# A change to a kernel

A Trainium2 kernel in raw Bass. Each change is traced through the code before it is run; then its result is given, and at the end why.

## The inputs

From the reference program:

~~~python
kernel_name = 'mk_adaln_d2_jaxref_r8_cc6af1'
~~~

The reference program's inputs, by name, type and shape:

~~~text
L0_attn_x: float32 [16, 256, 128]
L0_attn_Wq: float32 [128, 128]
L0_attn_Wk: float32 [128, 64]
L0_attn_Wv: float32 [128, 64]
L0_attn_Wo: float32 [128, 128]
L0_attn_head_scales: float32 [8]
L0_attn_head_dirs: float32 [8, 3]
L0_ffn_ln1_w: float32 [128]
L0_ffn_ln2_w: float32 [128]
L0_ffn_Wq: float32 [128, 128]
L0_ffn_Wk: float32 [128, 32]
L0_ffn_Wv: float32 [128, 32]
L0_ffn_Wo: float32 [128, 128]
L0_ffn_Wr: float32 [128, 8]
L0_ffn_Wg: float32 [8, 128, 256]
L0_ffn_Wu: float32 [8, 128, 256]
L0_ffn_Wd: float32 [8, 256, 128]
L0_c: float32 [16, 128]
L0_wmod: float32 [128, 768]
L1_attn_Wq: float32 [128, 128]
L1_attn_Wk: float32 [128, 128]
L1_attn_Wv: float32 [128, 128]
L1_attn_Wo: float32 [128, 128]
L1_ffn_Wr: float32 [128, 8]
L1_ffn_W1: float32 [8, 128, 512]
L1_ffn_W2: float32 [8, 512, 128]
L1_c: float32 [16, 128]
L1_wmod: float32 [128, 768]
~~~

## The kernel

This version passes the check below. Parts that the changes do not touch are left out, as marked.

~~~python
from contextlib import ExitStack
import numpy as np
import concourse.bass as bass
from concourse import mybir
ALU = mybir.AluOpType
ACT = mybir.ActivationFunctionType
F32 = mybir.dt.float32
F32R = mybir.dt.float32r
BF16 = mybir.dt.bfloat16
I32 = mybir.dt.int32
AX_X = mybir.AxisListType.X
P = 128
D = 128
S = 256
# ... lines 15 to 25 left out
class Attn:
    def __init__(self, index, layer, mod, heads, kv, causal, window, scale):
        self.index = index
# ... lines 29 to 35 left out
        self.scale = scale
# ... lines 37 to 41 left out
        self.first = NB * index
    def q_cols(self):
        return 384 if self.causal else 512
CFGS = [
# ... lines 46 to 49 left out
GROUPS = 4
# ... lines 51 to 67 left out
def select_constants():
    out = np.zeros((P, 3, 4, GROUPS, P), np.float32)
    for c in CFGS:
        for g in range(GROUPS):
# ... lines 72 to 80 left out
def max_place_constant():
    out = np.zeros((P, 2, GROUPS, P), np.float32)
    for c in CFGS[0:2]:
# ... lines 84 to 88 left out
def strip_constants():
    out = np.zeros((P, 2, 1 + 4 * 17), np.float32)
    for c in CFGS[0:2]:
# ... lines 92 to 97 left out
def expert_constants():
    out = np.zeros((P, 6, 8), np.float32)
# ... lines 100 to 103 left out
def adaln_two_layers(nc, a, out):
    with ExitStack() as ctx:
# ... lines 106 to 109 left out
        def sem(name):
            return ctx.enter_context(nc.semaphore(name))
# ... lines 112 to 115 left out
        ps_work = psum("ps_work", [P, 512])
        work = (ps_work[:], ps_four[:, 3, :])
        x_all = sb("x_all", [P, NB * BLK, D])
        res_all = sb("res_all", [P, NB * BLK, D])
        res_words = res_all[:].rearrange("p a d -> p (a d)")
        squares = res_words[:, 0:7 * P].rearrange("p (n m) -> p n m", n=7)
        ident_sb = sb("ident", [P, P])
        ident = ident_sb[:]
        ident_bf = sb("ident_bf", [P, P], BF16)
        masks = sb("masks", [P, 4, P], BF16)
        upper_ones = sb("upper_ones", [P, 2, P], BF16)
        rope = sb("rope", [P, 4, S])
        select = sb("select", [P, 4, GROUPS, P], F32R)
        max_place = sb("max_place", [P, 2, GROUPS, P], F32R)
        strips = sb("strips", [P, 2, 1 + 4 * 17])
        mod_t = sb("mod_t", [P, 2, 2, NB])
        expert_c = sb("expert_c", [P, 6, 8])
        half_neg = sb("half_neg", [P, 2])
        eps = sb("eps", [P, 2])
        one = sb("one", [P, 1])
        ln_w = sb("ln_w", [P, 2])
        silu_c = sb("silu_c", [P, 2, NB])
        c_rows = res_words[0:NB, 7 * P:9 * P].rearrange("p (n m) -> p n m", n=2)
        wmod = sb("wmod", [P, 2, 6 * D])
        wq = sb("wq", [P, 3, 2, D])
        kv_cols = [c.kv * c.hd for c in CFGS]
        wk_all = sb("wk_all", [P, 2 * sum(kv_cols)])
        wv_all = sb("wv_all", [P, sum(kv_cols)])
        wk = [wk_all[:, 2 * sum(kv_cols[:i]):2 * sum(kv_cols[:i + 1])].rearrange("p (t m) -> p t m", t=2)
              for i in range(3)]
        wv = [wv_all[:, sum(kv_cols[:i]):sum(kv_cols[:i + 1])] for i in range(3)]
        wo = sb("wo", [P, 3, D])
        dirs = sb("dirs", [8, 4])
        dir_rows = res_words[0:8, 9 * P:11 * P].rearrange("p (n m) -> p n m", n=2)
        dir_mix = sb("dir_mix", [P, D])
        wr = sb("wr", [P, 2, 8])
        wgu = sb("wgu", [P, 2, E0, F0])
        wg, wu = wgu[:, 0], wgu[:, 1]
# ... lines 154 to 167 left out
        h_t = h_both[:, 1]
# ... lines 169 to 171 left out
        q_st = sb("q_st", [P, RING, GROUPS, S], F32R)
        k_st = sb("k_st", [P, RING, GROUPS, S], F32R)
        v_all = sb("v_all", [P, RING * BLK * 16 * 9])
        v_tok = [v_all[:, 0:RING * BLK * c.kv * (c.hd + 1)].rearrange(
            "p (r k h e) -> p r k h e", r=RING, k=BLK, h=c.kv) for c in CFGS]
        row_max = sb("row_max", [P, 2, 3, 16])
        max_t = sb("max_t", [P, 2, S], F32R)
        attn_f32 = sb("attn_f32", [P, 4, 2, 512])
        probs = attn_f32[:, 0:2].rearrange("p a b c -> p (a b) c")
        o_strips = attn_f32[:, 2]
        recip = sb("recip", [P, 2, BLK * 16])
        o_both = sb("o_both", [P, 2, 2, S])
# ... lines 184 to 190 stand in the diff
        logits = rope_b[:].rearrange("p a s -> p (a s)")[:, 0:NB * BLK * 8].rearrange("p (k e) -> p k e", e=8)
        rt = mod[:].rearrange("p r a d -> p (r a d)").rearrange("p (n k e) -> p n k e", n=6, e=8)
        rt1 = sb("rt1", [P, 12, NB * BLK])
        one_hot = sb("one_hot", [P, NB * BLK, 8], BF16)
        slot_put = sb("slot_put", [P, NB * BLK], I32)
        slot_get = sb("slot_get", [P, NB * BLK], I32)
        weight_t = sb("weight_t", [P, 4, 8])
# ... lines 198 to 203 left out
        w1 = w12[:, 0:2 * F1].rearrange("p (s f) -> p s f", s=2)
        w2 = w12[:, 2 * F1:].rearrange("p (s f d) -> p s f d", s=2, f=F1 // P)
        rows_e = tanh_g.rearrange("p s (k d) -> p s k d", d=D)
        rows_t = gated
        hid_t = wgu[:].rearrange("p a e f -> p (a e f)").rearrange("p (s f t) -> p s f t", s=2, f=F1 // P)
        y_rows = act_t.rearrange("p s (k d) -> p s k d", d=D)
        y_all = attn_f32[:].rearrange("p a b (c d) -> p (a b c) d", d=D)
# ... lines 211 to 222 stand in the diff
        pro_pe = sem("pro_pe")
        pro_act = sem("pro_act")
        x_done = sem("x_done")
        res_done = sem("res_done")
        c_bcast_done = sem("c_bcast_done")
        mod_mm = sem("mod_mm")
        mod_out = sem("mod_out")
# ... lines 230 to 234 left out
        mv_done = sem("mv_done")
        var_done = sem("var_done")
# ... lines 237 to 245 left out
        ht_out = sem("ht_out")
# ... lines 247 to 258 left out
        sel_mm = sem("sel_mm")
# ... lines 260 to 297 left out
        rt_ht_out = sem("rt_ht_out")
# ... lines 299 to 322 left out
        ffn_mm = sem("ffn_mm")
        ffn_out = sem("ffn_out")
        ffn_store = [sem("ffn_store0"), sem("ffn_store1")]
        gathered = sem("gathered")
        y_gated = sem("y_gated")
        final_done = sem("final_done")
# ... lines 329 to 344 stand in the diff
            (wq[:, 2, 0, :], a["L1_attn_WqT"]), (wk[2][:, 0, :], a["L1_attn_WkT"]),
            (wv[2], a["L1_attn_WvT"]), (wo[:, 2, :], a["L1_attn_WoT"]),
            (wr[:, 0, :], a["L0_ffn_Wr"]), (wr[:, 1, :], a["L1_ffn_Wr"]),
            (wg, a["L0_ffn_Wg"].rearrange("e d f -> d e f")),
# ... lines 349 to 355 stand in the diff
        POST = ["combine", "ot", "y"]
        MAXIMA = ["rows", "place0", "place1"]
        BANK = {"mod": 0, "combine": 1, "ot": 0, "ht": 1, "y": 0, "q": 1, "k": 0, "qd": 1, "v": 0,
                "sel0": 1, "sel1": 0, "sel2": 1, "sel3": 0, "rows": 1, "place0": 0, "place1": 1}
        def slots(c, with_post, with_prep, with_next):
            prep = [n for n in PREP if n != "qd" or c.index == 0]
# ... lines 362 to 380 left out
        def at_least(eng, semaphore, value):
            if not isinstance(value, int) or value > 0:
                eng.wait_ge(semaphore, value)
        def n_of(c, b):
            return b + c.first
        def pairs_until(c, b):
            if isinstance(b, int) and b < 0:
# ... lines 388 to 398 left out
        def heads_until(c, b):
            if isinstance(b, int) and b < 0:
                return HEADS_BEFORE[c.index]
            return (b + 1) * c.heads + HEADS_BEFORE[c.index]
        def v_in_work(c):
            return work[BANK["v"]][:, 0:S].rearrange("p (k c) -> p k c", k=BLK)[:, :, 0:c.kv * c.hd].rearrange(
                "p k (h e) -> p k h e", e=c.hd)
        def flags(b):
            if not isinstance(b, int):
# ... lines 408 to 410 left out
        def block_of(x, i):
            return x[:, bass.ds(i, 1), :].rearrange("p o d -> p (o d)")
# ... lines 413 to 418 left out
        def sp_tail(sp):
            def load(e, s):
                at_least(sp, ffn_mm, e - 1)
                at_least(sp, xt_mm, e - 1)
                sp.dma_start(w1[:, s, :], a["L1_ffn_W1"][bass.ds(e, 1), :, :].rearrange("o d f -> d (o f)")
                             ).then_inc(ffn_load[s], 16)
                sp.dma_start(w2[:, s], a["L1_ffn_W2"][bass.ds(e, 1), :, :].rearrange("o (c p) d -> p (o c) d", p=P)
                             ).then_inc(ffn_load[s], 16)
                sp.dma_start(rows_e[:, s].rearrange("p k d -> p (k d)"),
                             slots_dram[bass.ds(e * CAP, CAP), :].rearrange("(p k) d -> p (k d)", p=P)
                             ).then_inc(ffn_load[s], 16)
            def store(e, s):
                sp.wait_ge(ffn_out, e + 1)
                sp.dma_start(y_dram[bass.ds(e * CAP, CAP), :].rearrange("(p k) d -> p (k d)", p=P),
                             y_rows[:, s].rearrange("p k d -> p (k d)")).then_inc(ffn_store[s], 16)
            sp.wait_ge(values_mm, heads_until(CFGS[2], NB - 1))
            sp.wait_ge(scattered, 16 * NB * BLK)
            load(0, 0)
            load(1, 1)
            with sp.Fori(0, E1 // 2 - 1) as g:
# ... lines 439 to 443 left out
            def put(b):
                sp.wait_ge(final_done, b + 1)
                sp.dma_start(OUT[:, bass.ds(b * BLK, BLK), :], x_all[:, bass.ds(b * BLK, BLK), :]
                             ).then_inc(out_store, 16)
            with sp.Fori(0, NB) as b:
                put(b)
            sp.wait_ge(out_store, 16 * NB)
# ... lines 451 to 471 left out
        def pool_moe(pool):
            pool_route(pool, 0)
            def chunk(t, s):
                pool.wait_ge(moe_gated, t + 1)
                xs = x_all[:, bass.ds(t * 4, 4), :]
# ... lines 477 to 480 left out
        def pool_route1(pool):
# ... lines 482 to 485 left out
            for k in range(NB * BLK):
                nc.gpsimd.indirect_dma_start(slots_dram[:], bass.IndirectOffsetOnAxis(ap=slot_put[:, k:k + 1], axis=0),
# ... lines 488 to 490 left out
            for k in range(NB * BLK):
                nc.gpsimd.indirect_dma_start(y_all[:, k, :], None, y_dram[:],
                                             bass.IndirectOffsetOnAxis(ap=slot_get[:, k:k + 1], axis=0)
                                             ).then_inc(gathered, 16)
        def act_prologue(act):
            act.wait_ge(pro_pe, 1)
            nc.scalar.activation(rt[:, 0, 0:2 * NB // 8, :].rearrange("p a b -> p (a b)"), ps_work[:, 0:2 * NB],
                                 ACT.Exp, scale=-1.0).then_inc(pro_act, 1)
        def act_route(act, layer):
            def entry(b, r2):
# ... lines 501 to 505 left out
                if layer == 0 and isinstance(b, int) and b == 0:
                    act.wait_ge(y_out, 2 * NB)
                if layer == 1 and isinstance(b, int) and b == 0:
                    act.wait_ge(y_out, 3 * NB)
                nc.scalar.copy(mod[:, r2].rearrange("p a d -> p (a d)"), ps_work[:, 0:3 * D]).then_inc(rt_mod_out, 1)
                if layer == 0:
                    act.wait_ge(res_done, b + 1)
                    at_least(act, rt_ht_mm, n - 1)
                    for k in range(BLK):
                        last = nc.scalar.activation(hn_tok[:, r2, k, :], block_of(res_all, b * BLK + k),
                                                    ACT.Square, scale=RSQRT_D, accum_out=ssq[:, r2, k:k + 1])
                    last.then_inc(rt_ssq, 1)
# ... lines 518 to 526 stand in the diff
                               ps_out[:, 0:BLK * 8].rearrange("p (k e) -> p k e", e=8)).then_inc(rt_logit, 1)
            entries(act, entry)
            act.wait_ge(rt_diff, layer + 1)
            nc.scalar.activation(rt[:, 1], rt[:, 0], ACT.Exp).then_inc(rt_exp, 1)
        def act_moe(act):
            act_route(act, 0)
            def chunk(t):
                for u in range(2 * E0):
# ... lines 535 to 537 left out
                    nc.scalar.activation(tanh_g[:, u % 2, :], ps_four[:, 2 * (u % 2), :], ACT.Tanh,
                                         scale=0.5).then_inc(tanh_done, 1)
# ... lines 540 to 542 left out
        def act_route1(act):
            act_route(act, 1)
            def expert(e, s):
                act.wait_ge(xt_mm, e + 1)
                at_least(act, up_mm, 4 * e - 4)
                nc.scalar.copy(rows_t[:, s, :], ps_work[:]).then_inc(xt_out, 1)
                for f in range(F1 // P):
                    act.wait_ge(up_mm, 4 * e + f + 1)
                    at_least(act, ffn_mm, e - 1)
                    nc.scalar.activation(hid_t[:, s, f, :], ps_four[:, f, :], ACT.Relu
                                         ).then_inc(relu_done, 1)
            for e in range(2):
                expert(e, e)
            with act.Fori(0, E1 // 2 - 1) as g:
                for s in range(2):
# ... lines 558 to 564 stand in the diff
                                    dirs[:, 0:3].unsqueeze(1).to_broadcast([8, 8, 3]), ALU.mult).then_inc(pro_dve, 1)
            dve.wait_ge(pro_dve, 2)
            nc.vector.tensor_scalar(dir_rows[:, 1, :], dir_rows[:, 0, :], dirs[:, 3:4], None,
                                    ALU.mult).then_inc(pro_dve, 1)
            dve.wait_ge(pro_act, 1)
            e = rt[:, 0, 0:2 * NB // 8, :].rearrange("p a b -> p (a b)")
            nc.vector.tensor_scalar(e, e, 1.0, None, ALU.add).then_inc(pro_dve, 1)
            dve.wait_ge(pro_dve, 4)
            nc.vector.reciprocal(e, e).then_inc(pro_dve, 1)
            dve.wait_ge(pro_dve, 5)
            nc.vector.tensor_tensor(silu_c[:].rearrange("p l b -> p (l b)"), ps_work[:, 0:2 * NB], e,
                                    ALU.mult).then_inc(pro_dve, 1)
            dve.wait_ge(pro_dve, 6)
            dve.wait_ge(pro_pe, 2)
            nc.vector.scalar_tensor_tensor(dir_mix[:], ident, 0.25, ps_work[:, P:2 * P], ALU.mult,
                                           ALU.add).then_inc(pro_dve, 1)
            dve.wait_ge(pro_pe, 3)
# ... lines 582 to 588 stand in the diff
                n = layer * NB + b
                if layer == 1:
                    dve.wait_ge(x_done, NB + b + 1)
                    for k in range(BLK):
                        last = nc.vector.bn_stats(stats6[:, r2, k, :], block_of(x_all, b * BLK + k))
                    last.then_inc(rt_stats, 1)
                    dve.wait_ge(rt_stats, b + 1)
                    at_least(dve, rt_mod_mm, n - 1)
                    if isinstance(b, int) and b < 2:
                        dve.wait_ge(mod_mm, (3 if layer else 2) * NB)
                    nc.vector.tensor_copy(c_bcast[:, r2, :], silu_c[:, layer, bass.ds(b, 1)].to_broadcast([P, P])
# ... lines 600 to 603 left out
                else:
                    at_least(dve, rt_mod_mm, n - 1)
                    if isinstance(b, int) and b < 2:
                        dve.wait_ge(mod_mm, (3 if layer else 2) * NB)
                    nc.vector.tensor_copy(c_bcast[:, r2, :], silu_c[:, layer, bass.ds(b, 1)].to_broadcast([P, P])
# ... lines 609 to 624 left out
                else:
                    for k in range(BLK):
                        last = nc.vector.tensor_scalar(hn_tok[:, r2, k, :], block_of(x_all, b * BLK + k),
# ... lines 628 to 644 left out
            index_down = expert_c[:, 0:1, :].to_broadcast(shape)
# ... lines 646 to 674 left out
            src, dst = 3, 4
            shift = 1
            while shift < n:
                link(nc.vector.tensor_copy(rt[:, dst, 0:shift], rt[:, src, 0:shift]))
                link(nc.vector.tensor_tensor(rt[:, dst, shift:], rt[:, src, shift:], rt[:, src, 0:n - shift], ALU.add))
                src, dst = dst, src
                shift *= 2
            link(nc.vector.tensor_tensor(rt[:, src], rt[:, src], counts, ALU.subtract))
            link(nc.vector.tensor_tensor(rt[:, src], rt[:, src], earlier, ALU.add))
            link(nc.vector.tensor_tensor(rt[:, src], rt[:, src], rt[:, 2], ALU.mult))
            link(nc.vector.tensor_reduce(rt1[:, 6, :], rt[:, src], AX_X, ALU.add))
            link(nc.vector.tensor_tensor(rt[:, 5], rt[:, 2], expert_c[:, 1:2, :].to_broadcast(shape), ALU.mult))
            link(nc.vector.tensor_reduce(rt1[:, 7, :], rt[:, 5], AX_X, ALU.add))
            token = expert_c[:, 2:6, :].rearrange("p a b -> p (a b)")
# ... lines 689 to 695 left out
        def dve_moe(dve):
            dve_route(dve, 0)
            def chunk(t, s):
# ... lines 699 to 724 left out
                nc.vector.tensor_copy(weight_t[:], rt[:, 2, bass.ds(t * 4, 4), :]).then_inc(weight_done, 1)
# ... lines 726 to 733 left out
                nc.vector.tensor_tensor(moe_y[:, s], acc[:], res_all[:, bass.ds(t * 4, 4), :], ALU.add
# ... lines 735 to 739 left out
                for k in range(2):
                    ins = nc.vector.tensor_tensor(moe_y[:, s, 2 * k:2 * k + 2, :], moe_y[:, s, 2 * k:2 * k + 2, :],
                                                  gates_all[:, bass.ds(t * 2 + k, 1), :].to_broadcast([P, BLK, D]),
# ... lines 743 to 749 left out
        def dve_route1(dve):
            dve_route(dve, 1)
            def expert(e, s):
                dve.wait_ge(ffn_mm, e + 1)
                if not isinstance(e, int) or e >= 2:
# ... lines 755 to 762 left out
            for b in range(NB):
                for k in range(BLK):
                    j = b * BLK + k
                    last = nc.vector.scalar_tensor_tensor(y_all[:, j, :], y_all[:, j, :], rt1[:, 3, j:j + 1],
                                                          gates_all[:, b, :], ALU.mult, ALU.mult)
                last.then_inc(y_gated, 1)
                dve.wait_ge(y_gated, b + 1)
# ... lines 770 to 776 stand in the diff
            last.then_inc(pro_pe, 1)
            pe.wait_ge(pro_dve, 6)
            nc.tensor.matmul(ps_work[:, P:2 * P], dir_rows[:, 0, :], dir_rows[:, 1, :], start=True, stop=True
                             ).then_inc(pro_pe, 1)
            pe.wait_ge(pro_dve, 7)
            for layer in range(2):
                for k in range(2):
                    last = nc.tensor.matmul(ps_work[:, (2 * layer + k) * NB:(2 * layer + k + 1) * NB],
                                            wmod[:, layer, k * D:(k + 1) * D], silu_c[:, layer, :],
# ... lines 786 to 793 stand in the diff
                n = layer * NB + b
                pe.wait_ge(rt_bcast, n + 1)
                if isinstance(b, int) and b == 0:
                    pe.wait_ge(y_out, (3 if layer else 2) * NB)
                at_least(pe, rt_ht_out, n)
                nc.tensor.matmul(ps_work[:, 0:3 * D], c_bcast[:, r2, :], wmod[:, layer, 3 * D:6 * D],
                                 start=True, stop=True).then_inc(rt_mod_mm, 1)
# ... lines 801 to 805 left out
                for k in range(BLK):
                    src = hn_tok[:, r2, k, :] if layer == 0 else h_tok[:, r2, k, :]
                    last = nc.tensor.transpose(ps_work[:, k * P:(k + 1) * P], src, ident)
                last.then_inc(rt_ht_mm, 1)
                pe.wait_ge(rt_ht_out, n + 1)
                at_least(pe, rt_logit, n)
                if isinstance(b, int) and b == 0:
                    pe.wait_ge(o_done, (3 if layer else 2) * NB)
                for k in range(BLK):
                    lhs = h_t[:, r2, k * P:(k + 1) * P]
                    last = nc.tensor.matmul(ps_out[:, k * 8:(k + 1) * 8], lhs, wr[:, layer, :], start=True, stop=True)
# ... lines 817 to 823 stand in the diff
                def up(u):
                    n = t * 2 * E0 + u
                    e, f = u // 2, u % 2
                    at_least(pe, act_done, n - 1)
                    for i, w in enumerate((wg, wu)):
                        last = nc.tensor.matmul(ps_four[:, 2 * f + i, :], w[:, e, f * P:(f + 1) * P], x_t,
# ... lines 830 to 850 left out
        def pe_route1(pe):
            pe_route(pe, 1)
            pe.wait_ge(rt_onehot, 1)
            pe.wait_ge(max_done, HEADS_BEFORE[2] + NB * CFGS[2].heads)
            hot = one_hot[:].rearrange("p k e -> p (k e)")
            n = NB * BLK * 8
            nc.tensor.matmul(ps_max[:, 0, 0:n], upper_ones[:, 0, :], hot, start=True, stop=True)
            nc.tensor.matmul(ps_max[:, 1, 0:n], upper_ones[:, 1, :], hot, start=True, stop=True).then_inc(rt_rank_mm, 1)
            def expert(e, s):
                pe.wait_ge(ffn_load[s], 24 * (e - s) + 48)
                at_least(pe, xt_out, e)
                for k in range(4):
                    last = nc.tensor.transpose(ps_work[:, k * P:(k + 1) * P], rows_e[:, s, k, :], ident)
# ... lines 864 to 875 left out
                last.then_inc(ffn_mm, 1)
            pe.wait_ge(routed, 1)
            for e in range(2):
                expert(e, e)
            with pe.Fori(0, E1 // 2 - 1) as g:
                for s in range(2):
# ... lines 882 to 902 stand in the diff
            sp_tail(sp)
        @block.gpsimd
        def _(pool):
            def ones_column(c):
                if c.index > 0:
                    pool.wait_ge(values_mm, HEADS_BEFORE[c.index])
                v = v_all[:, 0:RING * BLK * c.kv * (c.hd + 1)].rearrange("p (n e) -> p n e", e=c.hd + 1)
                nc.gpsimd.memset(v[:, :, c.hd:c.hd + 1], 1.0).then_inc(ones_ready, 1)
            nc.gpsimd.memset(zeros, 0.0).then_inc(zeros_ready, 1)
            nc.gpsimd.memset(half_neg[:], -0.5)
            nc.gpsimd.memset(eps[:], LN_EPS)
# ... lines 914 to 928 stand in the diff
                    dst = w[:, 1, :].rearrange("p (h e) -> p h e", e=c.hd)
                    if c.layer == 0:
                        nc.gpsimd.tensor_copy(dst[:, :, 0:half], src[:, :, half:])
                        last = nc.gpsimd.tensor_copy(dst[:, :, half:], src[:, :, 0:half])
# ... lines 933 to 950 stand in the diff
                    pool.wait_ge(mv_done, n + 1)
                    nc.gpsimd.tensor_tensor(var_eps[:, r2, :], mean_var[:, r2, :, 1], eps[:], ALU.add
                                            ).then_inc(var_done, 1)
                    pool.wait_ge(var_done, n + 1)
                    nc.gpsimd.tensor_tensor(rstd[:, r2, :], var_eps[:, r2, :], half_neg[:],
                                            ALU.pow).then_inc(rstd_done, 1)
# ... lines 957 to 971 left out
                if name in ("q", "k"):
# ... lines 973 to 976 left out
                    if c.index > 0 or i == 1:
                        at_least(pool, sel_mm, 4 * n)
# ... lines 979 to 988 left out
            def post(c, b, r, name):
                if name == "y" and c.index != 1:
                    pool.wait_ge(y_out, n_of(c, b) + 1)
                    xs = x_all[:, bass.ds(b * BLK, BLK), :]
                    nc.gpsimd.tensor_tensor(xs, xs, y_tok[:, r % 2], ALU.add).then_inc(x_done, 1)
            def maxima(c, b, r, name):
# ... lines 995 to 1005 stand in the diff
            def finish(c):
                post(c, NB - 1, (NB - 1) % RING, "y")
            run(pool, CFGS[0], start, segment, finish)
            run(pool, CFGS[1], start, segment, finish)
            pool_moe(pool)
            run(pool, CFGS[2], start, segment, finish)
            pool_route1(pool)
# ... lines 1013 to 1018 stand in the diff
                    act.wait_ge(mod_mm, n + 1)
                    at_least(act, y_out, n - RING + 1)
                    if c.index == 1:
                        nc.scalar.copy(mod[:, r].rearrange("p a d -> p (a d)"), work[BANK[name]][:, 0:3 * D]
                                       ).then_inc(mod_out, 1)
                        act.wait_ge(h_done, n - NB + 1)
                    else:
                        nc.scalar.copy(mod[:, r, 2, :], work[BANK[name]][:, 0:D]).then_inc(mod_out, 1)
                    if c.index == 1:
                        at_least(act, ht_mm, n - 1)
                        for k in range(BLK):
                            last = nc.scalar.activation(hn_tok[:, r2, k, :], h_tok[:, r, k, :], ACT.Square, scale=RSQRT_D,
                                                        accum_out=ssq[:, r2, k:k + 1])
                        last.then_inc(ssq_done, 1)
                if name == "ht":
# ... lines 1034 to 1040 stand in the diff
                                             scale=mod_t[:, c.layer, 1, bass.ds(b, 1)]).then_inc(ht_out, 1)
                if name == "qd":
                    act.wait_ge(qd_mm, n + 1)
                    at_least(act, sel_mm, 4 * n)
                    nc.scalar.copy(split[:, 0, 0, :], work[BANK[name]][:, 0:S]).then_inc(q_hi, 1)
                if name == "v":
                    act.wait_ge(v_mm, n + 1)
                    at_least(act, values_mm, heads_until(c, b - RING))
                    nc.scalar.copy(v_tok[c.index][:, r, :, :, 0:c.hd], v_in_work(c)).then_inc(v_out, 1)
                if name[:3] == "sel":
                    j = int(name[3])
                    act.wait_ge(sel_mm, 4 * n + j + 1)
                    if j % 2 == 0:
                        at_least(act, values_mm, heads_until(c, b - RING))
                    dst = (q_st, k_st)[j // 2][:, r, 2 * (j % 2):2 * (j % 2) + 2, :]
                    src = work[BANK[name]].rearrange("p (g s) -> p g s", g=2)
                    if j < 2:
                        nc.scalar.copy(dst, src).then_inc(sel_out, 1)
                    else:
                        nc.scalar.activation(dst, src, ACT.Identity, bias=strips[:, c.kind, 0:1]
                                             ).then_inc(sel_out, 1)
            def post(c, b, r, name):
                n, r2 = n_of(c, b), r % 2
                if name == "ot":
                    act.wait_ge(ot_mm, n + 1)
                    at_least(act, y_mm, n)
                    nc.scalar.copy(o_t[:, r2, :], work[BANK[name]][:, 0:S]).then_inc(ot_out, 1)
            def maxima(c, b, r, name):
                n, r2 = n_of(c, b), r % 2
                if name != "rows":
                    return
                act.wait_ge(mt_mm, n + 1)
# ... lines 1073 to 1080 stand in the diff
                        if name != "qd" or c.index == 0:
                            prep(c, b, b, name)
                maxima(c, 0, 0, "rows")
            def pair_out(c, b, p):
                base = 32 * (p % 4)
                act.wait_ge(values_mm, HEADS_BEFORE[c.index] + b * c.heads + 2 * p + 2)
                if p == 0:
                    at_least(act, combined, n_of(c, b))
                nc.scalar.copy(o_strips[base:base + c.hd + 1, p // 4, :], ps_out[0:c.hd + 1, :]
                               ).then_inc(strips_out, 1)
            def segment(c, b, r):
                w = c.q_cols()
                for h, (_, before, behind) in enumerate(slots(c, *flags(b))):
# ... lines 1094 to 1097 left out
                    nc.scalar.activation(probs[:, h % 4, 0:w], ps_exp[:, h % 3, 0:w], ACT.Exp, scale=c.scale
# ... lines 1099 to 1107 left out
            run(act, CFGS[0], start, segment, finish)
            run(act, CFGS[1], start, segment, finish)
            act_moe(act)
            run(act, CFGS[2], start, segment, finish)
            act_route1(act)
        @block.vector
        def _(dve):
            dve_prologue(dve)
            def prep(c, b, r, name):
# ... lines 1117 to 1123 stand in the diff
                        dve.wait_ge(moe_done, NB // 2)
                    for k in range(BLK):
                        last = nc.vector.bn_stats(stats6[:, r2, k, :], block_of(x_all, b * BLK + k))
                    last.then_inc(stats_done, 1)
                    dve.wait_ge(stats_done, n + 1)
                    at_least(dve, mod_mm, n - 1)
                    nc.vector.tensor_copy(c_bcast[:, r2, :], silu_c[:, c.layer, bass.ds(b, 1)].to_broadcast([P, P])
# ... lines 1131 to 1143 left out
                    for k in range(BLK):
                        last = nc.vector.tensor_scalar(h_tok[:, r, k, :], block_of(x_all, b * BLK + k),
# ... lines 1146 to 1160 left out
                if name in ("q", "k"):
# ... lines 1162 to 1167 left out
                    nc.vector.tensor_tensor(rope_a[0:m, i, :], work[BANK[name]][0:m, 0:S], rope[0:m, t, :], ALU.mult)
                    nc.vector.tensor_tensor(rope_b[0:m, i, :], work[BANK[name]][0:m, S:2 * S], rope[0:m, t + 1, :],
                                            ALU.mult).then_inc(rope_done, 1)
                if name == "qd":
                    dve.wait_ge(q_hi, n + 1)
                    nc.vector.tensor_tensor(split[:, 0, 1, :], work[BANK[name]][:, 0:S], split[:, 0, 0, :].bitcast(F32),
                                            ALU.subtract).then_inc(q_lo, 1)
            def post(c, b, r, name):
                n, r2 = n_of(c, b), r % 2
                if name == "combine":
# ... lines 1178 to 1180 left out
                    po = work[BANK[name]][:, 0:rows * (c.hd + 1)].rearrange("p (h e) -> p h e", e=c.hd + 1)
# ... lines 1182 to 1187 left out
                if name == "y":
                    dve.wait_ge(y_mm, n + 1)
                    y = work[BANK[name]][:, 0:S].rearrange("p (k d) -> p k d", k=BLK)
                    if c.index != 1:
                        if isinstance(b, int):
# ... lines 1193 to 1195 left out
                    else:
                        nc.vector.tensor_tensor(y_tok[:, r2], y, h_tok[:, r], ALU.add).then_inc(y_out, 1)
                        dve.wait_ge(y_out, n + 1)
                        nc.vector.tensor_scalar(res_all[:, bass.ds(b * BLK, BLK), :], y_tok[:, r2], CLIP, -CLIP,
                                                ALU.min, ALU.max).then_inc(res_done, 1)
            def head_max(c, b, r, h):
# ... lines 1202 to 1207 left out
                src = ps_max[:, h % 2, 0:c.q_cols()].rearrange("p (k s) -> p k s", k=parts)
                nc.vector.tensor_reduce(row_max[:, r2, 0:parts, h], src, AX_X, ALU.max).then_inc(max_done, 1)
# ... lines 1210 to 1213 left out
            def maxima(c, b, r, name):
                n, r2 = n_of(c, b), r % 2
                if name == "rows":
                    dve.wait_ge(mt_hi, n + 1)
                    nc.vector.tensor_tensor(max_t[32:32 + c.heads, r2, :], work[BANK[name]][0:c.heads, 0:S],
                                            max_t[0:c.heads, r2, :].bitcast(F32), ALU.subtract).then_inc(mt_out, 1)
                else:
# ... lines 1221 to 1223 left out
                    nc.vector.tensor_tensor(half, half.bitcast(F32), work[BANK[name]].rearrange("p (g s) -> p g s", g=2),
# ... lines 1225 to 1243 left out
            run(dve, CFGS[0], start, segment, finish)
            run(dve, CFGS[1], start, segment, finish)
            dve_moe(dve)
            run(dve, CFGS[2], start, segment, finish)
            dve_route1(dve)
        @block.tensor
        def _(pe):
            pe_prologue(pe)
            def prep(c, b, r, name, free):
                n, r2 = n_of(c, b), r % 2
                m = c.kv * c.hd
                bank = work[BANK[name]]
                at_least(pe, *free)
                if name == "mod":
                    pe.wait_ge(c_bcast_done, n + 1)
                    first, w = (0, 3 * D) if c.index == 1 else (2 * D, D)
                    nc.tensor.matmul(bank[:, 0:w], c_bcast[:, r2, :],
                                     wmod[:, c.layer, c.mod + first:c.mod + first + w],
                                     start=True, stop=True).then_inc(mod_mm, 1)
                if name == "ht":
                    if c.index == 1:
                        pe.wait_ge(hn_done, n - NB + 1)
                        src = hn_tok[:, r2]
                    else:
                        pe.wait_ge(xhat_done, n + 1)
                        src = h_tok[:, r]
                    for k in range(BLK):
                        last = nc.tensor.transpose(bank[:, k * P:(k + 1) * P], src[:, k, :], ident)
                    last.then_inc(ht_mm, 1)
                if name == "q":
                    pe.wait_ge(ht_out, n + 1)
                    for i in range(2):
                        last = nc.tensor.matmul(bank[:, i * S:(i + 1) * S], wq[:, c.index, i, :], h_t[:, r2, :],
                                                start=True, stop=True)
                    last.then_inc(q_mm, 1)
                if name == "k":
                    for i in range(2):
                        last = nc.tensor.matmul(bank[0:m, i * S:(i + 1) * S], wk[c.index][:, i, :],
                                                h_t[:, r2, :], start=True, stop=True)
# ... lines 1283 to 1287 left out
                if name == "v":
                    for k in range(BLK):
                        last = nc.tensor.matmul(bank[:, k * P:k * P + m], h_t[:, r2, k * P:(k + 1) * P],
                                                wv[c.index], start=True, stop=True)
                    last.then_inc(v_mm, 1)
                if name[:3] == "sel":
# ... lines 1294 to 1297 left out
                    for g in range(2):
                        for part in range(2):
                            last = nc.tensor.matmul(bank[:, g * S:(g + 1) * S],
                                                    select[0:rows, 2 * i + part, 2 * (j % 2) + g, :],
                                                    split[0:rows, i, part, :], start=(part == 0), stop=(part == 1))
                    last.then_inc(sel_mm, 1)
            def post(c, b, r, name, free):
                n, r2 = n_of(c, b), r % 2
                bank = work[BANK[name]]
                pe.wait_ge(*free)
                if name == "combine":
# ... lines 1309 to 1312 left out
                    for k in range(BLK):
                        for g in range(c.pairs // 4):
                            for i in range(2):
                                at = i * S + k * P
                                last = nc.tensor.matmul(columns[:, k, g, i], o_strips[:, g, at:at + P],
                                                        strips[:, c.kind, 1:1 + w], start=True, stop=True)
                    last.then_inc(combined, 1)
                if name == "ot":
                    pe.wait_ge(o_done, n + 1)
                    for k in range(BLK):
                        last = nc.tensor.transpose(bank[:, k * P:(k + 1) * P], o_tok[:, r2, k, :], ident)
# ... lines 1324 to 1356 left out
            def exp_scores(c, b, r, h):
# ... lines 1358 to 1365 left out
                elif isinstance(b, int) and b == 0:
# ... lines 1367 to 1385 left out
            def values(c, b, r, h):
# ... lines 1387 to 1393 left out
                for kb in range(BLK):
                    first = P if c.causal and kb == 1 else 0
                    last = nc.tensor.matmul(ps_out[0:c.hd + 1, (h % 2) * S + first:(h % 2 + 1) * S],
                                            v_tok[c.index][:, r, kb, kv, :],
                                            probs[:, h % 4, kb * S:kb * S + S - first],
                                            start=(kb == 0), stop=(kb == 1), skip_group_check=True)
                last.then_inc(values_mm, 1)
            def maxima(c, b, r, name, free):
                n, r2 = n_of(c, b), r % 2
                bank = work[BANK[name]]
                pe.wait_ge(*free)
                if name == "rows":
# ... lines 1406 to 1409 left out
                    for k in range(BLK):
                        last = nc.tensor.transpose(bank[0:c.heads, k * P:(k + 1) * P],
                                                   row_max[:, r2, k, 0:c.heads], ident)
                    last.then_inc(mt_mm, 1)
                else:
                    j = int(name[5])
                    pe.wait_ge(mt_out, n + 1)
                    for g in range(2):
                        last = nc.tensor.matmul(bank[:, g * S:(g + 1) * S], max_place[:, c.kind, 2 * j + g, :],
                                                max_t[:, r2, :], start=True, stop=True)
                    last.then_inc(place_mm, 1)
            readers = {"mod": (mod_out, 1, 1), "ht": (ht_out, 1, 1), "q": (q_rope, 1, 1), "k": (k_rope, 1, 1),
# ... lines 1422 to 1431 left out
            def tracked(free):
                def step(f):
                    def g(c, b, r, name):
                        f(c, b, r, name, free[BANK[name]])
                        free[BANK[name]] = reader_of(c, b, name)
                    return g
                return step(post), step(prep), step(maxima)
# ... lines 1439 to 1446 stand in the diff
                            prep_step(c, b, b, name)
                for h in range(c.heads):
                    max_scores(c, 0, 0, h)
                for name in MAXIMA:
                    maxima_step(c, 0, 0, name)
            def segment(c, b, r):
                n = n_of(c, b)
# ... lines 1454 to 1471 left out
            run(pe, CFGS[0], start, segment, finish)
            run(pe, CFGS[1], start, segment, finish)
            pe_moe(pe)
            run(pe, CFGS[2], start, segment, finish)
            pe_route1(pe)
_SHAPES = {"squares": square_constants, "rope": rope_tables, "experts": expert_constants,
           "select": select_constants, "max_place": max_place_constant, "strips": strip_constants}
_INS = ["L0_attn_x", "L0_attn_Wq", "L0_attn_Wk", "L0_attn_Wv", "L0_attn_Wo", "L0_attn_head_scales",
        "L0_attn_head_dirs", "L0_ffn_ln1_w", "L0_ffn_ln2_w", "L0_ffn_Wq", "L0_ffn_Wk", "L0_ffn_Wv", "L0_ffn_Wo",
        "L0_ffn_Wr", "L0_ffn_Wg", "L0_ffn_Wu", "L0_ffn_Wd", "L0_c", "L0_wmod", "L1_ffn_Wr", "L1_ffn_W1", "L1_ffn_W2",
        "L1_c", "L1_wmod"]
# ... lines 1483 to 1498 left out
~~~

## The check

Each version is built for the chip and then run in the instruction-level simulator with its race detector on. The run must end, and the outputs must be finite and agree with the reference within bounds. A version can fail by a data race, a semaphore race, a deadlock, NaN or inf, wrong values, a read of memory that it has not written, or a refusal by the build. The simulator fills memory that was never written with NaN and refuses most reads of bytes that still belong to an earlier tile.

## Change 1, to the kernel above

~~~diff
--- before.py
+++ after.py
@@ -184,7 +184,7 @@
         o_tok = o_both[:, 0].rearrange("p a (k d) -> p a k d", d=D)
         o_t = o_both[:, 1]
         y_tok = sb("y_tok", [P, 2, BLK, D])
-        zeros = attn_f32[:, 0, 0, :]
+        zeros = attn_f32[:, 3, 0, :]
         ht_all = attn_f32[:].rearrange("p a b c -> p (a b c)")
         gates_all = sb("gates_all", [P, NB, D])
         stage = gates_all[:].rearrange("p b d -> p (b d)")
@@ -211,12 +211,13 @@
         slots_dram = nc.dram_tensor("slots_dram", [2 * TOKENS, D], F32, kind="Internal").ap()
         y_dram = nc.dram_tensor("y_dram", [TOKENS, D], F32, kind="Internal").ap()
         loads = sem("loads")
+        loads_late = sem("loads_late")
+        x_first = sem("x_first")
         x_load = sem("x_load")
         sel_load = sem("sel_load")
         select_ready = sem("select_ready")
         zeros_ready = sem("zeros_ready")
         ones_ready = sem("ones_ready")
-        folded = sem("folded")
         rotated = sem("rotated")
         zero_store = sem("zero_store")
         pro_dve = sem("pro_dve")
@@ -329,16 +330,19 @@
         out_store = sem("out_store")
         X = a["L0_attn_x"].rearrange("b (k p) d -> p (b k) d", p=P)
         OUT = out.rearrange("b (k p) d -> p (b k) d", p=P)
-        dma_list = [
-            (squares, a["squares"]), (ident, a["squares"][:, 0, :]), (rope[:], a["rope"]), (expert_c[:], a["experts"]),
-            (strips[:], a["strips"]),
-            (c_rows[:, 0, :], a["L0_c"]), (c_rows[:, 1, :], a["L1_c"]),
+        place_stage = res_words[:, 11 * P:11 * P + 2 * GROUPS * P]
+        first_loads = [
+            (ident, a["squares"][:, 0, :]), (c_rows[:, 0, :], a["L0_c"]), (c_rows[:, 1, :], a["L1_c"]),
+            (dirs[:, 0:3], a["L0_attn_head_dirs"]),
+            (dirs[:, 3:4], a["L0_attn_head_scales"].rearrange("(h o) -> h o", o=1)),
             (wmod[:, 0, :], a["L0_wmod"]), (wmod[:, 1, :], a["L1_wmod"]),
             (wq[:, 0, 0, :], a["L0_attn_Wq"]), (wk[0][:, 0, :], a["L0_attn_Wk"]),
             (wv[0], a["L0_attn_Wv"]), (wo[:, 0, :], a["L0_attn_Wo"]),
-            (dirs[:, 0:3], a["L0_attn_head_dirs"]),
-            (dirs[:, 3:4], a["L0_attn_head_scales"].rearrange("(h o) -> h o", o=1)),
-            (wq[:, 1, 0, :], a["L0_ffn_Wq"]), (wk[1][:, 0, :], a["L0_ffn_Wk"]),
+            (rope[:], a["rope"]), (strips[:], a["strips"]), (squares, a["squares"]),
+            (place_stage, a["max_place"].rearrange("p k g m -> p (k g m)")),
+        ]
+        late_loads = [
+            (expert_c[:], a["experts"]), (wq[:, 1, 0, :], a["L0_ffn_Wq"]), (wk[1][:, 0, :], a["L0_ffn_Wk"]),
             (wv[1], a["L0_ffn_Wv"]), (wo[:, 1, :], a["L0_ffn_Wo"]),
             (ln_w[:, 0:1], a["L0_ffn_ln1_w"].rearrange("(h o) -> h o", o=1)),
             (ln_w[:, 1:2], a["L0_ffn_ln2_w"].rearrange("(h o) -> h o", o=1)),
@@ -349,7 +353,6 @@
             (wu, a["L0_ffn_Wu"].rearrange("e d f -> d e f")),
             (wd[:], a["L0_ffn_Wd"].rearrange("e (c p) d -> p e c d", p=P)),
         ]
-        N_LOADS = len(dma_list)
         def n_of(c, b):
             return b + c.first
         PREP = ["mod", "ht", "q", "k", "qd", "v", "sel0", "sel1", "sel2", "sel3"]
@@ -518,9 +521,12 @@
                 act.wait_ge(rt_ht_mm, n + 1)
                 at_least(act, rt_logit_mm, n - 1)
                 if layer == 0:
-                    nc.scalar.copy(ht_all[:, bass.ds(b * S, S)], ps_work[:, 0:S])
-                nc.scalar.copy(h_t[:, r2, :], ps_work[:, 0:S]).then_inc(rt_ht_out, 1)
+                    nc.scalar.activation(ht_all[:, bass.ds(b * S, S)], ps_work[:, 0:S], ACT.Identity,
+                                         scale=ln_w[:, 1:2])
+                    nc.scalar.activation(h_t[:, r2, :], ps_work[:, 0:S], ACT.Identity, scale=ln_w[:, 1:2]
+                                         ).then_inc(rt_ht_out, 1)
                 if layer == 1:
+                    nc.scalar.copy(h_t[:, r2, :], ps_work[:, 0:S]).then_inc(rt_ht_out, 1)
                     nc.scalar.copy(res_all[:, bass.ds(b * BLK, BLK), :], h_tok[:, r2]).then_inc(rt_kept, 1)
                 act.wait_ge(rt_logit_mm, n + 1)
                 nc.scalar.copy(logits[:, bass.ds(b * BLK, BLK), :],
@@ -558,7 +564,7 @@
                     expert(g * 2 + (2 + s), s)
         def dve_prologue(dve):
             nc.vector.memset(dir_rows[:], 0.0).then_inc(pro_dve, 1)
-            dve.wait_ge(loads, 16 * N_LOADS)
+            dve.wait_ge(loads, 16 * len(first_loads))
             dve.wait_ge(pro_dve, 1)
             nc.vector.tensor_tensor(dir_rows[:, 0, :].rearrange("p (h e) -> p h e", e=16)[:, :, 0:3],
                                     ident[0:8, 0:8].unsqueeze(2).to_broadcast([8, 8, 3]),
@@ -582,7 +588,8 @@
             both = ps_work[:, 0:4 * NB].rearrange("p (l k b) -> p l k b", l=2, k=2)
             nc.vector.tensor_copy(mod_t[:, :, 0, :], both[:, :, 0, :])
             nc.vector.tensor_scalar(mod_t[:, :, 1, :], both[:, :, 1, :], 1.0, None, ALU.add).then_inc(pro_dve, 1)
-            nc.vector.memset(o_strips, 0.0).then_inc(pro_dve, 1)
+            nc.vector.memset(o_strips, 0.0)
+            nc.vector.tensor_copy(max_place[:].rearrange("p k g m -> p (k g m)"), place_stage).then_inc(pro_dve, 1)
         chain = [0]
         def dve_route(dve, layer):
             def entry(b, r2):
@@ -770,7 +777,7 @@
                 xs = x_all[:, b * BLK:(b + 1) * BLK, :]
                 nc.vector.tensor_tensor(xs, xs, y_all[:, b * BLK:(b + 1) * BLK, :], ALU.add).then_inc(final_done, 1)
         def pe_prologue(pe):
-            pe.wait_ge(loads, 16 * N_LOADS)
+            pe.wait_ge(loads, 16 * len(first_loads))
             for layer in range(2):
                 last = nc.tensor.transpose(ps_work[:, layer * NB:(layer + 1) * NB], c_rows[:, layer, :],
                                            ident[0:NB, 0:NB])
@@ -786,8 +793,6 @@
                                             start=True, stop=True)
             last.then_inc(pro_pe, 1)
             pe.wait_ge(pro_dve, 9)
-            pe.wait_ge(rotated, 1)
-            pe.wait_ge(select_ready, 1)
             pe.wait_ge(ones_ready, 2)
         def pe_route(pe, layer):
             def entry(b, r2):
@@ -817,7 +822,6 @@
                 last.then_inc(rt_logit_mm, 1)
             entries(pe, entry)
         def pe_moe(pe):
-            pe.wait_ge(folded, 2)
             pe_route(pe, 0)
             def chunk(t):
                 x_t = ht_all[:, bass.ds(t * 512, 512)]
@@ -882,21 +886,25 @@
                     expert(g * 2 + (2 + s), s)
         @block.sync
         def _(sp):
-            for dst, src in dma_list:
-                sp.dma_start(dst, src).then_inc(loads, 16)
             stage_sel = stage.rearrange("p (a b) -> p a b", a=4)
             sel_dram = a["select"].rearrange("p a b g m -> p a b (g m)")
-            sp.dma_start(stage[:, 0:2 * GROUPS * P], a["max_place"].rearrange("p k g m -> p (k g m)")
-                         ).then_inc(sel_load, 16)
             k = NB * BLK // 8
-            for n in range(8):
+            for dst, src in first_loads[0:5]:
+                sp.dma_start(dst, src).then_inc(loads, 16)
+            sp.dma_start(x_all[:, 0:k, :], X[:, 0:k, :]).then_inc(x_first, 16)
+            for dst, src in first_loads[5:]:
+                sp.dma_start(dst, src).then_inc(loads, 16)
+            sp.dma_start(stage_sel, sel_dram[:, 0]).then_inc(sel_load, 16)
+            for n in range(1, 8):
                 sp.dma_start(x_all[:, n * k:(n + 1) * k, :], X[:, n * k:(n + 1) * k, :]).then_inc(x_load, 16)
+            for dst, src in late_loads:
+                sp.dma_start(dst, src).then_inc(loads_late, 16)
             sp.wait_ge(zeros_ready, 1)
             for n in range(8):
                 sp.dma_start(slots_dram[n * CAP:(n + 1) * CAP, :].rearrange("(p k) d -> p (k d)", p=P),
                              zeros).then_inc(zero_store, 16)
-            for n in range(3):
-                sp.wait_ge(select_ready, n + 1)
+            for n in range(1, 3):
+                sp.wait_ge(select_ready, n)
                 if n == 2:
                     sp.wait_ge(moe_done, NB // 2)
                 sp.dma_start(stage_sel, sel_dram[:, n]).then_inc(sel_load, 16)
@@ -914,15 +922,10 @@
             nc.gpsimd.memset(one[:], 1.0)
             ones_column(CFGS[0])
             nc.gpsimd.memset(max_t[:].bitcast(F32), 0.0).then_inc(ones_ready, 1)
-            pool.wait_ge(loads, 16 * N_LOADS)
+            pool.wait_ge(loads, 16 * len(first_loads))
             nc.gpsimd.tensor_copy(ident_bf[:], squares[:, 0, :])
             nc.gpsimd.tensor_copy(masks[:], squares[:, 1:5, :])
-            nc.gpsimd.tensor_copy(upper_ones[:], squares[:, 5:7, :])
-            nc.gpsimd.tensor_scalar(wq[:, 1, 0, :], wq[:, 1, 0, :], ln_w[:, 0:1], None, ALU.mult)
-            nc.gpsimd.tensor_scalar(wk[1][:, 0, :], wk[1][:, 0, :], ln_w[:, 0:1], None, ALU.mult)
-            nc.gpsimd.tensor_scalar(wv[1], wv[1], ln_w[:, 0:1], None, ALU.mult).then_inc(folded, 1)
-            pool.wait_ge(folded, 1)
-            for c in CFGS:
+            def rotate(c):
                 for w in (wq[:, c.index], wk[c.index]):
                     half = c.hd // 2
                     src = w[:, 0, :].rearrange("p (h e) -> p h e", e=c.hd)
@@ -933,18 +936,9 @@
                     else:
                         nc.gpsimd.tensor_copy(dst[:, :, 0:half], src[:, :, 1::2])
                         last = nc.gpsimd.tensor_copy(dst[:, :, half:], src[:, :, 0::2])
-            last.then_inc(rotated, 1)
-            pool.wait_ge(sel_load, 16)
-            nc.gpsimd.tensor_copy(max_place[:].rearrange("p k g m -> p (k g m)"), stage[:, 0:2 * GROUPS * P]
-                                  ).then_inc(select_ready, 1)
-            def load_select(c):
-                at_least(pool, sel_mm, 4 * c.first)
-                pool.wait_ge(sel_load, 16 * (c.index + 2))
-                nc.gpsimd.tensor_copy(select[:].rearrange("p b g m -> p (b g m)"), stage).then_inc(select_ready, 1)
-            load_select(CFGS[0])
-            nc.gpsimd.tensor_scalar(wr[:, 0, :], wr[:, 0, :], ln_w[:, 1:2], None, ALU.mult)
-            nc.gpsimd.tensor_scalar(wg, wg, ln_w[:, 1:2], None, ALU.mult)
-            nc.gpsimd.tensor_scalar(wu, wu, ln_w[:, 1:2], None, ALU.mult).then_inc(folded, 1)
+                last.then_inc(rotated, 1)
+            rotate(CFGS[0])
+            pool.wait_ge(rotated, 1)
             def prep(c, b, r, name):
                 n, r2 = n_of(c, b), r % 2
                 if name == "mod":
@@ -995,11 +989,15 @@
                 pass
             def start(c):
                 if c.index > 0:
-                    load_select(c)
                     ones_column(c)
                 for b in (0, 1):
                     for name in PREP:
                         prep(c, b, b, name)
+                if c.index == 0:
+                    pool.wait_ge(loads_late, 16 * len(late_loads))
+                    nc.gpsimd.tensor_copy(upper_ones[:], squares[:, 5:7, :]).then_inc(ones_ready, 1)
+                    rotate(CFGS[1])
+                    rotate(CFGS[2])
             def segment(c, b, r):
                 for _, before, behind in slots(c, *flags(b)):
                     walk(c, b, r, post, prep, maxima, before + behind)
@@ -1013,6 +1011,10 @@
         @block.scalar
         def _(act):
             act_prologue(act)
+            def load_select(c):
+                at_least(act, sel_mm, 4 * c.first)
+                act.wait_ge(sel_load, 16 * (c.index + 1))
+                nc.scalar.copy(select[:].rearrange("p b g m -> p (b g m)"), stage).then_inc(select_ready, 1)
             def prep(c, b, r, name):
                 n, r2 = n_of(c, b), r % 2
                 if name == "mod":
@@ -1034,7 +1036,8 @@
                     act.wait_ge(ht_mm, n + 1)
                     at_least(act, v_mm, n - 1)
                     if c.index == 1:
-                        nc.scalar.copy(h_t[:, r2, :], work[BANK[name]][:, 0:S]).then_inc(ht_out, 1)
+                        nc.scalar.activation(h_t[:, r2, :], work[BANK[name]][:, 0:S], ACT.Identity,
+                                             scale=ln_w[:, 0:1]).then_inc(ht_out, 1)
                     else:
                         nc.scalar.activation(h_t[:, r2, :], work[BANK[name]][:, 0:S], ACT.Identity,
                                              bias=mod_t[:, c.layer, 0, bass.ds(b, 1)],
@@ -1073,8 +1076,10 @@
                 at_least(act, place_mm, 2 * n - 2)
                 nc.scalar.copy(max_t[0:c.heads, r2, :], work[BANK[name]][0:c.heads, 0:S]).then_inc(mt_hi, 1)
             def start(c):
+                load_select(c)
                 if c.index == 0:
                     act.wait_ge(ones_ready, 2)
+                else:
                     act.wait_ge(zero_store, 16 * 8)
                 for b in (0, 1):
                     for name in PREP:
@@ -1117,7 +1122,10 @@
                 n, r2 = n_of(c, b), r % 2
                 if name == "mod":
                     if c.index == 0:
-                        dve.wait_ge(x_load, 16 * 8)
+                        if isinstance(b, int) and b < 2:
+                            dve.wait_ge(x_first, 16)
+                        else:
+                            dve.wait_ge(x_load, 16 * 7)
                     elif c.index == 1:
                         dve.wait_ge(x_done, b + 1)
                     else:
@@ -1439,8 +1447,11 @@
             def start(c):
                 first = (rt_ht_out, NB) if c.index == 2 else (y_out, c.first)
                 post_step, prep_step, maxima_step = tracked({0: first, 1: (o_done, c.first)})
+                pe.wait_ge(rotated, c.index + 1)
+                pe.wait_ge(select_ready, c.index + 1)
                 if c.index > 0:
-                    pe.wait_ge(ones_ready, c.index + 2)
+                    pe.wait_ge(loads_late, 16 * len(late_loads))
+                    pe.wait_ge(ones_ready, c.index + 3)
                 for b in (0, 1):
                     for name in PREP:
                         if name != "qd" or c.index == 0:
~~~

### Trace

1. The hunks, in order.
- `zeros` moves from `attn_f32[:, 0, 0, :]` to `attn_f32[:, 3, 0, :]`.
- Semaphores `loads_late` and `x_first` appear; `folded` goes.
- `dma_list` becomes `first_loads` and `late_loads`; `place_stage` is a slice of `res_words`; `N_LOADS` goes.
- Route layer 0: ACT scales `ht_all` and `h_t` by `ln_w[:, 1:2]`; the layer 1 copy moves into its own branch.
- DVE prologue: new load count, and `max_place` copied from `place_stage`.
- PE prologue and `pe_moe`: waits on `rotated`, `select_ready` and `folded` go.
- SP: new DMA order and `select_ready` thresholds.
- Pool: folding, `max_place` and `load_select` go; `rotate(c)` is split; `upper_ones` is made in `start(CFGS[0])`.
- ACT: gets `load_select`, a scaled `ht` for index 1, and a moved `zero_store` wait.
- DVE `mod`: waits on `x_first` or `x_load`. PE `start`: new waits.

2. Does the new `zeros` collide with anything? `attn_f32` is [P, 4, 2, 512]; `probs` is 0:2 and `o_strips` is 2, so 3 belongs only to `ht_all` and `y_all`. `ht_all` is written by ACT in `act_route(act, 0)`, after `start(CFGS[1])`, where ACT does `act.wait_ge(zero_store, 16 * 8)`. All eight stores have finished reading by then. In CFGS[0] ACT writes only planes 0 to 2, so dropping the wait there exposes nothing.

3. Staging in `res_words`. `ht_all` takes 4096 columns at `b * S`, so NB is 16, and `res_all` is 16*2*128 = 4096 words, or 32P. `squares` is 0:7P, `c_rows` 7P:9P, `dir_rows` 9P:11P, `place_stage` 11P:19P. They are disjoint and in range; 2*4*128 = 1024 matches the source. The DVE memset of `dir_rows` touches no DMA target.

4. `max_place`. DVE waits for `16 * len(first_loads)`, which includes the `place_stage` DMA. `pro_dve` counts: memset 1, mult 2, scale 3, add 4, reciprocal 5, silu 6, `dir_mix` 7, `mod_t` 8, and the last copy 9. PE waits for 9 before any use. The `o_strips` memset lost its own increment, but the copy follows it on DVE's strict FIFO and reports later. The two touch different buffers, so no read-after-write arises. The next writes of `res_all` come from DVE's own `y` post at index 1.

5. `squares` is now read late, by Pool's `upper_ones` copy. Can `res_all` be overwritten first? The writer is the DVE `y` post with `c.index == 1`, fed by `y_mm`. PE enters CFGS[1] only after `pe.wait_ge(ones_ready, c.index + 3)`, that is 4. Pool's increments run: `ones_column(CFGS[0])` 1, `max_t` 2, `upper_ones` 3, `ones_column(CFGS[1])` 4, then 5 for CFGS[2]. So 4 implies the copy was done; at index 2 PE asks for 5, also reached. ACT's and the PE prologue's threshold of 2 still means `max_t`.

6. `rotated`. Each `rotate` gives one increment: 1, 2, 3; PE waits for index + 1. `rotate(CFGS[0])` needs first loads, which hold `wq[:, 0, 0, :]` and `wk[0]`. The other two run after `pool.wait_ge(loads_late, 16 * len(late_loads))`, with the wait using the full sum. Each rotation reads `w[:, 0]` and writes `w[:, 1]`, so the removed `folded` wait guarded a dependency that is gone. Pool's memsets of `eps` and `half_neg` are still followed by `pool.wait_ge(rotated, 1)` before `prep` reads them. `masks` and `ident_bf` precede the first increment, so PE at `start` is covered.

7. The select ring through `stage`. SP issues slice 0 (sel_load 16). ACT `load_select(CFGS[0])` waits for 16, copies 2048 words, and `select_ready` is 1. SP at n=1 waits for 1 and loads; sel_load becomes 32. ACT at index 1 waits for sel_mm 64 and sel_load 32, and `select_ready` is 2. SP at n=2 waits for 2 and for `moe_done` 8; sel_load becomes 48; ACT at index 2, after `act_moe`, reaches 48, and `select_ready` is 3. PE waits for 1, 2, 3. Only one select DMA is in flight, so no partial counts mix.
   Does it hang? Before n=1, SP needs only `zeros_ready`, a Pool memset issued first. The late loads wait on nothing. ACT's sel_mm 64 was finished by CFGS[0].

8. `stage` is `gates_all`. Its moe writer lies in lines left out, but route 0 starts from `pe.wait_ge(y_out, ... 2 * NB)`, and those `y` results depend on select matmuls of CFGS[1], which depend on `select_ready` 2, ACT's copy. A gate value derived from `rt_mod_mm` is therefore after ACT's read, whatever engine writes it.

9. Could an unseen PE wait hold the old numbering of `select_ready`? Lines 1294 to 1297 are left out. The old order could come through Pool's program order, since Pool produced the sums behind the split operands after its own copy. The printed lines show no stale count.

10. Folding. The old weights were scaled per input row d; `h_t` has d on partitions, so scaling `h_t` by `ln_w` per partition yields the same products. Index 1 q, k and v all read `h_t`, and the rotated copies come from unscaled weights. In route 0, `wr[:, 0]` takes scaled `h_t`, and `wg` and `wu` take scaled `ht_all`. Layer 1 copies unscaled. The residual uses `h_tok`, untouched. `rt_ht_out` still rises once per entry. Identity with a [P, 1] scale from PSUM to SBUF is within what the Trainium skill's ScalarE page states an ACTIVATE takes: a per-partition scale pointer.

11. Who orders ACT's read of `ln_w` after its DMA? ACT has no wait on `loads_late`. It waits for `ht_mm` n+1 at n ≥ 16, which PE produces after `pe.wait_ge(loads_late, ...)`. Route 0 comes later through `rt_ht_mm`. `wr`, `wg`, `wu`, `wd` and the second and third weight sets are read by PE after the same wait; `expert_c` is read by DVE behind logits from PE.

12. x. k is 4, so `x_first` covers rows 0:4, blocks 0 and 1. DVE uses it for integer b < 2; a loop variable or b ≥ 2 waits for 112, all seven other DMAs. Pool's `y` post reads a block after `y_out`, hence after DVE's wait for that block. PE's and Pool's prologue loads use the same full total of `loads`.

13. Weighing: no missing edge, count or operand rule surfaces. The riskiest new access is ACT's read of `ln_w`, closed by PE's `loads_late` wait at `start`; next is the late `squares` read, closed by `ones_ready` 4. Remaining doubt rests on unprinted lines. The forecast is that the version passes.

Verdict before the run: it passes the check (chance of passing: 84 in 100).

### Result

The version passed the check.

## Why change 1 passed

A near version failed with a data race:

~~~text
RaceCondition: Single-core race (core 0)
READ(eps) without proper synchronization with prior op WRITE(eps) which is Pool instruction #7, but this READ is only synchronized with Pool instructions through #4.
Prior Instruction I-207 :  PL Memset out=[dt.float32@eps_set:[[2, 128], [1, 2]]] mode=Const constant=925353388 
Current Instruction I-219 :  PL TensorTensor wait:S[mv_done]>=1 out=[dt.float32@var_eps_set:[[4, 128], [1, 2]]] in=[dt.float32@mean_var_set+1:[[8, 128], [2, 2]], dt.float32@eps_set:[[2, 128], [1, 2]]] op=AluOpType.add  update:S[var_done]++1
~~~

From that version to this one:

~~~diff
--- before.py
+++ after.py
@@ -939,4 +939,5 @@
                 last.then_inc(rotated, 1)
             rotate(CFGS[0])
+            pool.wait_ge(rotated, 1)
             def prep(c, b, r, name):
                 n, r2 = n_of(c, b), r % 2
~~~

The rearranged Pool prologue could most easily have broken at `eps`. `nc.gpsimd.memset(eps[:], LN_EPS)` carries no increment, and the first `mod` step reads `eps[:]` on the same engine after waiting only for `mv_done`, which comes from another engine.

In the kernel before the change, `pool.wait_ge(folded, 1)` stood between them. The instruction that raised `folded` came after the memset, so the wait also ordered it. Change 1 removed it, and `pool.wait_ge(rotated, 1)` after `rotate(CFGS[0])` takes its place.

The near version differs only by lacking that line. Its message names the pair: Memset I-207 writing `eps_set`, which is Pool instruction #7, and TensorTensor I-219 reading it after `mv_done`, while synchronized with Pool only through #4.

The deciding rule comes from the message: program order on Pool does not count as synchronization for a read of an earlier Pool write. The GPSIMD page of the Trainium skill gives the chip hazard as a read of partitions that a different core wrote. Both operands here cover [P, 2], so by that map each core likely reads its own bytes; harm on a chip is not run. `half_neg` also has a memset without an increment, but its read follows `pool.wait_ge(var_done, n + 1)`, which a later Pool instruction raises; the message does not name it.

The trace in hindsight. Step 6 decided it: it names the memsets of `eps` and `half_neg` and closes them with `pool.wait_ge(rotated, 1)`, the line whose absence failed. One clause there is incomplete: "the removed `folded` wait guarded a dependency that is gone". This holds for the fold before the rotation, but that wait also ordered the `eps` memset before Pool's read, and this dependency remains; the next sentences cover it by the new wait.

The recounts hold: `pro_dve` 9, `ones_ready` 3, 4 and 5, `x_load` 112, `sel_load` 16, 32 and 48, and `res_words` disjoint up to 19P of 32P.

Step 8 rested on left-out lines for who writes `gates_all`, and step 9 on the left-out `sel` waits. The simulator pass shows no fault from either; a chip is not run.

To carry over. When a change removes a same-engine wait on Pool along with the work it was named for, list every earlier Pool write that it also ordered, memsets without increments included, and check that another wait that orders them too, or an explicit drain, stands before Pool's first read of them.
